# A change to a kernel

A Trainium2 kernel in raw Bass. Each change is traced through the code before it is run; then its result is given, and at the end why.

## The inputs

From the reference program:

~~~python
kernel_name = 'mk_decoder_postln_d1_seqx_r8_1a380c'
~~~

The reference program's inputs, by name, type and shape:

~~~text
x: float32 [2, 256, 512]
ctx_4096: float32 [2, 512, 512]
L0_attn_in_proj_w: float32 [18560, 512]
L0_attn_conv_w: float32 [10240, 1, 4]
L0_attn_conv_b: float32 [10240]
L0_attn_dt_bias: float32 [128]
L0_attn_D: float32 [128]
L0_attn_norm_w: float32 [8192]
L0_attn_out_proj_w: float32 [512, 8192]
L0_xattn_Wq_w: float32 [512, 512]
L0_xattn_Wq_b: float32 [512]
L0_xattn_Wk_w: float32 [512, 512]
L0_xattn_Wk_b: float32 [512]
L0_xattn_fn_w: float32 [512]
L0_xattn_qn_w: float32 [512]
L0_xattn_kn_w: float32 [512]
L0_ffn_qweight_gu: uint32 [64, 2752]
L0_ffn_qzeros_gu: uint32 [4, 344]
L0_ffn_scales_gu: float32 [4, 2752]
L0_ffn_g_idx_gu: int32 [512]
L0_ffn_qweight_down: uint32 [172, 512]
L0_ffn_qzeros_down: uint32 [10, 64]
L0_ffn_scales_down: float32 [10, 512]
L0_ffn_g_idx_down: int32 [1376]
~~~

## The kernel

This version passes the check below. Parts that the changes do not touch are left out, as marked.

~~~python
from contextlib import ExitStack
import numpy as np
import concourse.bass as bass
from concourse import mybir
ALU = mybir.AluOpType
ACT = mybir.ActivationFunctionType
F32 = mybir.dt.float32
F32R = mybir.dt.float32r
BF16 = mybir.dt.bfloat16
P = 128
BATCH, SEQ, HID = 2, 256, 512
TOK = BATCH * SEQ
KT = HID // P
TT = TOK // P
HEADS, HEAD_DIM, STATE, GROUPS, TAPS = 128, 64, 128, 8, 4
# ... lines 16 to 18 left out
BLK = 3 * P
# ... lines 20 to 24 left out
CHUNKS = [(c, min(c + 512, 2 * FF)) for c in range(0, 2 * FF, 512)]
FTILES = [(HID * b + k, min(P, (FF - HID * b) // KT)) for b in range(3) for k in range(KT)]
LN_EPS, GATE_EPS, RMS_EPS = 1e-5, 1e-5, 1e-6
def reach(eng, sem, value):
    if not (isinstance(value, int) and value <= 0):
        eng.wait_ge(sem, value)
def split_product(nc, out, w_hi, w_lo, x_hi, x_lo, first, last, extra=False):
    pairs = ((w_hi, x_hi), (w_hi, x_lo), (w_lo, x_hi))
    for n, (w, x) in enumerate(pairs):
# ... lines 34 to 36 left out
def mamba(nc, ctx, dram, out_acc, feat, k_t, ident, neg_half):
    sem = lambda name: ctx.enter_context(nc.semaphore(name))
# ... lines 39 to 55 left out
    ld_w = [sem("ld_w0"), sem("ld_w1")]
    ld_rows = [sem(f"ld_rows{q}") for q in range(4)]
    with ExitStack() as part:
        sb = lambda name, shape, dt=F32: part.enter_context(nc.sbuf_tensor(name, shape, dt))
        xt = sb("xt", [P, KT, TOK])
        d_row = sb("d_row", [P, HEADS])
# ... lines 62 to 69 left out
        dexp = sb("dexp", [P, TOK])
        dln = sb("dln", [P, TOK])
        dpos = sb("dpos", [P, TOK])
        dt_h = sb("dt_h", [P, TOK])
        cs = sb("cs", [P, TOK])
        dsum, da, rest1, rest2 = dpos, dabs, dexp, dln
        tables = {"gu": (4, 2 * FF, 86), "dn": (10, HID, P)}
        flat, flat_rest, flat3, packed, nibbles, zeros = {}, {}, {}, {}, {}, {}
        for m, (groups, cols, parts) in tables.items():
            n = groups * cols // P
            flat[m] = sb(f"flat_{m}", [P, n])
            flat_rest[m] = sb(f"flat_rest_{m}", [P, 2, n])
            flat3[m] = sb(f"flat3_{m}", [P, 3, n], BF16)
            words = groups * cols // PACK // parts
            packed[m] = sb(f"packed_{m}", [parts, words], mybir.dt.uint32)
            nibbles[m] = sb(f"nibbles_{m}", [parts, PACK * words], mybir.dt.uint32)
            zeros[m] = sb(f"zeros_{m}", [parts, PACK * words], BF16)
        ld_tab, tab_s, tab_out = sem("ld_tab"), {m: sem(f"tab_{m}") for m in tables}, sem("tab_out")
        wk = sb("wk", [P, KT, HID])
        rows = sb("k_rows", [P, 3, HID])
        neg_half8 = sb("neg_half8", [P, 8])
        ssf, msf, rf = sb("ssf", [P, 8]), sb("msf", [P, 8]), sb("rf", [P, 8])
        ssk, msk, rk = sb("ssk", [P, 8]), sb("msk", [P, 8]), sb("rk", [P, 8])
        fn = sb("fn", [P, 2, HID])
        src_t = sb("src_t", [P, 2, KT, P])
        kb = sb("kb", [P, 2, HID])
        scratch = sb("scratch", [P, HID], BF16)
        mov6 = sb("mov6", [P, 6, TOK], BF16)
        sta6 = sb("sta6", [P, 6, TOK], BF16)
        pre = sb("pre", [P, 2, TOK])
        v = sb("v", [P, 2, TOK])
        th = sb("th", [P, 2, TOK])
        bc = sb("bc", [P, 2, 2, TOK])
        ld_const, ld_out, ld_dt = sem("ld_const"), sem("ld_out"), sem("ld_dt")
        ld_x = [sem(f"ld_x{kt}") for kt in range(KT)]
        ld_side = [sem("ld_side_b"), sem("ld_side_c")]
        x_hi_s, x_lo_s, dt_split, dt_mm, small = [sem(n) for n in "x_hi_s x_lo_s dt_split dt_mm small_s".split()]
        side_hi, side_lo, side_mm = sem("side_hi"), sem("side_lo"), sem("side_mm")
# ... lines 108 to 114 stand in the diff
        consts = ((neg_half8, "neg_half8"), (neg_a, "neg_a"), (dt_bias, "dt_bias"), (ident, "ident"), (conv_w, "conv_w"),
                  (conv_b, "conv_b"), (mask, "mask"), (norm_w, "norm_w"),
                  (ones_row, "ones_row"), (neg_half, "neg_half"), (ones2, "ones2"))
        all_consts = 16 * (len(consts) + 1)
        def over_groups(eng, step):
            step(0, 0)
            step(1, 1)
            with eng.Fori(2, GROUPS - 2, 2) as g:
                step(g, 0)
                step(g + 1, 1)
            step(GROUPS - 2, 0)
            step(GROUPS - 1, 1)
        with nc.Block() as block:
            @block.sync
            def _(sp):
# ... lines 130 to 135 stand in the diff
                        reach(sp, side_lo, 2 * g + s - 1)
# ... lines 137 to 150 stand in the diff
                    sp.wait_ge(tab_s[m], 5 + PACK + 1)
                    for r in range(3):
                        sp.dma_start(dram[f"scale3_{m}"][r].rearrange("(p n) -> p n", p=P), flat3[m][:, r, :])\
                            .then_inc(tab_out, 16)
                    sp.dma_start(dram[f"zero_{m}"].rearrange("(p n) -> p n", p=zeros[m].shape[0]), zeros[m][:])\
                        .then_inc(tab_out, 16)
                for n in range(2):
                    sp.dma_start(raw_main[:, n, :], dram["w_main"][n]).then_inc(ld_w[n], 16)
                sp.wait_ge(dt_dve, 14)
                sp.dma_start(dram["mov_rows"], mov6[:]).then_inc(rows_out, 16)
                sp.dma_start(dram["sta_rows"], sta6[:]).then_inc(rows_out, 16)
                sp.wait_ge(rows_out, 32)
                for q in range(4):
                    for dst, src in ((mov, "mov_rows"), (sta, "sta_rows")):
                        sp.dma_start(dst[32 * q:32 * q + 6, :, :],
                                     dram[src][4 * q:4 * q + 4].rearrange("h r t -> r h t")).then_inc(ld_rows[q], 16)
                sp.wait_ge(ld_out, 16)
                sp.wait_ge(tab_out, 16 * 8)
            @block.tensor
            def _(pe):
                def project(bank, k):
                    for kt in range(KT):
                        ks = slice(kt * P, kt * P + P)
                        ins = split_product(nc, banks[bank][:], w_hi[:, k, ks], w_lo[:, k, ks], x_hi[:, kt, :],
                                            x_lo[:, kt, :], kt == 0, kt == KT - 1)
                    return ins
                def scores(g, buf):
                    reach(pe, bc_s, 2 * g + 2)
                    reach(pe, cb_s, 2 * g)
                    for b in range(BATCH):
                        o = b * SEQ
                        nc.tensor.matmul(banks[2 + b][:, 0:SEQ], bc[:, buf, 0, o:o + P], bc[:, buf, 1, o:o + SEQ],
                                         start=True, stop=True)
                        nc.tensor.matmul(banks[2 + b][:, SEQ:BLK], bc[:, buf, 0, o + P:o + SEQ],
                                         bc[:, buf, 1, o + P:o + SEQ], start=True, stop=True).then_inc(cb_mm, 1)
                def transpose_features(buf):
                    for kt in range(KT):
                        ins = nc.tensor.transpose(banks[5][:, kt * P:kt * P + P], fn[:, buf, kt * P:kt * P + P],
                                                  ident[:])
                    ins.then_inc(k_tr, 1)
                def keys(g, buf):
                    reach(pe, k_src, g + 1)
                    reach(pe, k_b, g)
                    for kt in range(KT):
                        ins = nc.tensor.matmul(banks[6][:], src_t[:, buf, kt, :], wk[:, kt, :], start=(kt == 0),
                                               stop=(kt == KT - 1))
                    ins.then_inc(k_mm, 1)
                def transpose_keys(g, buf):
                    reach(pe, k_n, g + 1)
                    reach(pe, k_out, g)
                    for kt in range(KT):
                        ins = nc.tensor.transpose(banks[7][:, kt * P:kt * P + P], kb[:, buf, kt * P:kt * P + P],
                                                  ident[:])
                    ins.then_inc(k_tr2, 1)
                pe.wait_ge(dt_split, 2)
                for kt in range(KT):
                    pe.wait_ge(x_lo_s, kt + 1)
                    ks = slice(kt * P, kt * P + P)
                    ins = split_product(nc, banks[4][:], w_hi[:, 2, ks], w_lo[:, 2, ks], x_hi[:, kt, :],
                                        x_lo[:, kt, :], kt == 0, kt == KT - 1)
                ins.then_inc(dt_mm, 1)
                def step(g, buf):
                    for s in range(2):
                        reach(pe, side_hi, 2 * g + s + 1)
                        reach(pe, side_lo, 2 * g + s + 1)
                        reach(pe, pre_s, 2 * g + s - 1)
                        project(s, s).then_inc(side_mm, 1)
                        if s == 0 and not (isinstance(g, int) and g <= 1):
                            transpose_keys(g - 2, buf)
                    if isinstance(g, int) and g == 0:
                        pe.wait_ge(ld_const, all_consts)
                        pe.wait_ge(dt_dve, 3)
                        for t in range(TT):
                            nc.tensor.transpose(banks[4][:, t * P:t * P + P], dt_h[:, t * P:t * P + P], ident[:])\
                                .then_inc(dt_tr, 1)
                        pe.wait_ge(ld_wk, 64)
                    reach(pe, f_n, g + 1)
                    reach(pe, k_src, g)
                    transpose_features(buf)
                    if not (isinstance(g, int) and g == 0):
                        scores(g - 1, 1 - buf)
                    keys(g, buf)
                over_groups(pe, step)
                transpose_keys(GROUPS - 2, 0)
                scores(GROUPS - 1, 1)
# ... lines 236 to 244 stand in the diff
                    act.wait_ge(ld_x[kt], 16)
                    nc.scalar.activation(x_hi[:, kt, :], xt[:, kt, :], ACT.Copy).then_inc(x_hi_s, 1)
                def halve(g, s):
                    reach(act, ld_side[s], 16 * g + 16)
                    reach(act, side_mm, 2 * g + s - 1)
                    nc.scalar.activation(w_hi[:, s, :], raw[:, s, :], ACT.Copy).then_inc(side_hi, 1)
                def take_scores(g):
                    for b in range(BATCH):
                        reach(act, cb_mm, 2 * g + b + 1)
                        nc.scalar.activation(cb[:, bass.ds(g, 1), b, :].rearrange("p a n -> p (a n)"),
                                             banks[2 + b][:, 0:BLK], ACT.Copy).then_inc(cb_s, 1)
                halve(0, 0)
                halve(0, 1)
                act.wait_ge(ld_const, all_consts)
                act.wait_ge(dt_mm, 1)
                nc.scalar.activation(dabs[:], banks[4][:], ACT.Abs, bias=dt_bias[:]).then_inc(dt_act, 1)
                act.wait_ge(dt_act, 1)
# ... lines 262 to 273 stand in the diff
                                         ACT.Copy).then_inc(k_out, 1)
                def square_keys(g, buf):
                    reach(act, k_b, g + 1)
                    act.wait_ge(f_sq, 8)
                    reach(act, k_sq, g)
                    nc.scalar.activation(scratch[:], kb[:, buf, :], ACT.Square, accum_out=ssk[:, bass.ds(g, 1)])\
                        .then_inc(k_sq, 1)
                def step(g, buf):
                    m = 2 * g
                    for s in range(2):
                        reach(act, side_mm, m + s + 1)
                        reach(act, v_s, 8 * g - 1 + s)
                        nc.scalar.activation(pre[:, s, :], banks[s][:], ACT.Copy).then_inc(pre_s, 1)
                        if not (isinstance(g, int) and g == GROUPS - 1):
                            halve(g + 1, s)
                        if s == 0 and not (isinstance(g, int) and g == 0):
                            square_keys(g - 1, 1 - buf)
# ... lines 291 to 297 stand in the diff
                    def tanh(s):
                        reach(act, v_s, 8 * g + 7 + s)
                        reach(act, bc_s, m + s - 1)
                        nc.scalar.activation(th[:, s, :], v[:, s, :], ACT.Tanh).then_inc(th_s, 1)
                    reach(act, k_tr, g + 1)
                    reach(act, k_mm, g - 1)
                    nc.scalar.activation(src_t[:, buf].rearrange("p a b -> p (a b)"), banks[5][:], ACT.Copy)\
# ... lines 305 to 310 stand in the diff
                square_keys(GROUPS - 1, 1)
                take_keys(GROUPS - 2)
                take_scores(GROUPS - 1)
                take_keys(GROUPS - 1)
            @block.vector
            def _(dve):
                dve.wait_ge(dt_split, 1)
                nc.vector.tensor_tensor(w_lo[:, 2, :], raw[:, 2, :], w_hi[:, 2, :].bitcast(F32), ALU.subtract)\
                    .then_inc(dt_split, 1)
                for kt in range(KT):
                    dve.wait_ge(x_hi_s, kt + 1)
                    nc.vector.tensor_tensor(x_lo[:, kt, :], xt[:, kt, :], x_hi[:, kt, :].bitcast(F32),
                                            ALU.subtract).then_inc(x_lo_s, 1)
                def halve(g, s):
                    reach(dve, ld_side[s], 16 * g + 16)
                    reach(dve, side_hi, 2 * g + s + 1)
                    reach(dve, side_mm, 2 * g + s - 1)
                    nc.vector.tensor_tensor(w_lo[:, s, :], raw[:, s, :], w_hi[:, s, :].bitcast(F32), ALU.subtract)\
                        .then_inc(side_lo, 1)
                halve(0, 0)
                halve(0, 1)
                dve.wait_ge(ld_const, all_consts)
                nc.vector.tensor_scalar(conv_w[:], conv_w[:], 0.5, None, ALU.mult).then_inc(small, 1)
                nc.vector.tensor_scalar(conv_b[:], conv_b[:], 0.5, None, ALU.mult).then_inc(small, 1)
                nc.vector.tensor_copy(d_col[0:64, :], d_row[0:64, 0:HEADS:2]).then_inc(small, 1)
                nc.vector.tensor_copy(d_col[64:P, :], d_row[64:P, 1:HEADS:2]).then_inc(small, 1)
                nc.vector.tensor_copy(ident16[:], ident[:]).then_inc(small, 1)
                for half in range(2):
                    nc.vector.tensor_copy(mask16[:, half, :], mask[:]).then_inc(small, 1)
                dve.wait_ge(small, 7)
                dve.wait_ge(dt_act, 1)
                nc.vector.tensor_scalar(dpos[:], banks[4][:], dt_bias[:], 0.0, ALU.add, ALU.max).then_inc(dt_dve, 1)
                dve.wait_ge(dt_act, 3)
                dve.wait_ge(dt_dve, 1)
                nc.vector.tensor_tensor(dsum[:], dpos[:], dln[:], ALU.add).then_inc(dt_dve, 1)
                dve.wait_ge(dt_dve, 2)
                nc.vector.tensor_scalar(dt_h[:], dsum[:], 0.001, 100.0, ALU.max, ALU.min).then_inc(dt_dve, 1)
                def split_table(m):
                    done, f, rest, parts = tab_s[m], flat[m], flat_rest[m], flat3[m]
                    nc.vector.tensor_copy(parts[:, 0, :], f[:]).then_inc(done, 1)
                    dve.wait_ge(done, 1)
                    nc.vector.tensor_tensor(rest[:, 0, :], f[:], parts[:, 0, :], ALU.subtract).then_inc(done, 1)
                    dve.wait_ge(done, 2)
                    nc.vector.tensor_copy(parts[:, 1, :], rest[:, 0, :]).then_inc(done, 1)
                    dve.wait_ge(done, 3)
                    nc.vector.tensor_tensor(rest[:, 1, :], rest[:, 0, :], parts[:, 1, :], ALU.subtract)\
                        .then_inc(done, 1)
                    dve.wait_ge(done, 4)
                    nc.vector.tensor_copy(parts[:, 2, :], rest[:, 1, :]).then_inc(done, 1)
                    for r in range(PACK):
                        nc.vector.tensor_scalar(nibbles[m][:, r::PACK], packed[m][:], 4 * r, 15,
# ... lines 362 to 370 stand in the diff
                    nc.vector.scalar_tensor_tensor(out=fn[:, buf, :],
                                                   in0=feat[:, bass.ds(g, 1), :].rearrange("p a n -> p (a n)"),
                                                   scalar=rf[:, bass.ds(g, 1)], in1=rows[:, 0, :], op0=ALU.mult,
                                                   op1=ALU.mult).then_inc(f_n, 1)
                def bias_keys(g, buf):
                    reach(dve, k_mm, g + 1)
                    reach(dve, k_tr2, g - 1)
                    reach(dve, k_n, g - 1)
                    nc.vector.tensor_tensor(kb[:, buf, :], banks[6][:], rows[:, 2, :], ALU.add).then_inc(k_b, 1)
                def mean_keys(g):
                    reach(dve, k_sq, g + 1)
                    nc.vector.tensor_scalar(msk[:, bass.ds(g, 1)], ssk[:, bass.ds(g, 1)], 1.0 / HID, RMS_EPS,
                                            ALU.mult, ALU.add).then_inc(k_ms, 1)
                def scale_keys(g, buf):
                    reach(dve, k_b, g + 1)
                    reach(dve, k_rs, g + 1)
                    nc.vector.scalar_tensor_tensor(out=kb[:, buf, :], in0=kb[:, buf, :], scalar=rk[:, bass.ds(g, 1)],
                                                   in1=rows[:, 1, :], op0=ALU.mult, op1=ALU.mult).then_inc(k_n, 1)
                def step(g, buf):
# ... lines 390 to 395 stand in the diff
                        col = TILES + GROUPS * s + g
                        reach(dve, pre_s, m + s + 1)
                        reach(dve, th_s, m + s - 1)
                        reach(dve, bc_s, m + s - 1)
                        w = conv_w[:, bass.ds(col, 1), TAPS - 1:TAPS].rearrange("p a b -> p (a b)")
                        nc.vector.tensor_scalar(v[:, s, :], pre[:, s, :], w, conv_b[:, bass.ds(col, 1)], ALU.mult,
# ... lines 402 to 407 stand in the diff
                            conv_tap(nc, k, v[:, s, :], pre[:, s, :], conv_w, TILES + GROUPS * s + g)\
                                .then_inc(v_s, 1)
                    if before_last:
                        halve(g + 1, 1)
                    if after_first:
# ... lines 413 to 419 stand in the diff
                        decay()
                    if isinstance(g, int) and g == 1:
# ... lines 422 to 427 stand in the diff
                    for s in range(2):
                        reach(dve, th_s, m + s + 1)
                        nc.vector.scalar_tensor_tensor(out=bc[:, buf, s, :], in0=th[:, s, :], scalar=1.0,
                                                       in1=v[:, s, :], op0=ALU.add, op1=ALU.mult).then_inc(bc_s, 1)
                def decay():
                    dve.wait_ge(ones_set, 2)
                    dve.wait_ge(dt_dve, 3)
                    nc.vector.tensor_scalar(da[:], dt_h[:], neg_a[:], None, ALU.mult).then_inc(dt_dve, 1)
                    dve.wait_ge(dt_dve, 4)
                    for b in range(BATCH):
                        o = b * SEQ
                        nc.vector.tensor_tensor_scan(cs[:, o:o + SEQ], ones_row[:], da[:, o:o + SEQ], 0.0,
                                                     ALU.mult, ALU.add).then_inc(dt_dve, 1)
                    dve.wait_ge(dt_dve, 6)
                    nc.vector.tensor_copy(mov6[:, 0, :], cs[:]).then_inc(dt_dve, 1)
                    dve.wait_ge(dt_dve, 7)
                    nc.vector.tensor_tensor(rest1[:], cs[:], mov6[:, 0, :], ALU.subtract).then_inc(dt_dve, 1)
                    dve.wait_ge(dt_dve, 8)
                    nc.vector.tensor_copy(mov6[:, 2, :], rest1[:]).then_inc(dt_dve, 1)
                    dve.wait_ge(dt_dve, 9)
                    nc.vector.tensor_tensor(rest2[:], rest1[:], mov6[:, 2, :], ALU.subtract).then_inc(dt_dve, 1)
                    dve.wait_ge(dt_dve, 10)
                    nc.vector.tensor_copy(mov6[:, 4, :], rest2[:]).then_inc(dt_dve, 1)
                    dve.wait_ge(dt_dve, 11)
                    for r in range(3):
                        nc.vector.tensor_scalar(sta6[:, 2 * r + 1, :], mov6[:, 2 * r, :], -1.0, None, ALU.mult)\
                            .then_inc(dt_dve, 1)
                over_groups(dve, step)
                bias_keys(GROUPS - 1, 1)
                mean_keys(GROUPS - 1)
                scale_keys(GROUPS - 1, 1)
            @block.gpsimd
            def _(pool):
# ... lines 461 to 468 stand in the diff
                        .then_inc(k_rs, 1)
                def step(g, buf):
                    if not (isinstance(g, int) and g == 0):
                        root(g - 1)
                    reach(pool, f_n, g + 1)
                    nc.gpsimd.tensor_copy(feat[:, bass.ds(g, 1), :].rearrange("p a n -> p (a n)"), fn[:, buf, :])\
                        .then_inc(f_keep, 1)
                over_groups(pool, step)
                root(GROUPS - 1)
    with ExitStack() as part:
        main_loop(nc, ctx, part, dram, out_acc, dict(
            x_hi=x_hi, x_lo=x_lo, ident=ident, ident16=ident16, mask16=mask16, ones2=ones2, neg_half=neg_half,
            conv_w=conv_w, conv_b=conv_b, norm_w=norm_w, d_col=d_col, dt_tok=dt_tok, cb=cb, banks=banks,
            raw=raw_main, mov=mov, sta=sta, ld_w=ld_w, ld_rows=ld_rows))
    keep.close()
def conv_tap(nc, k, v, pre, conv_w, col):
    v3 = v.rearrange("p (b t) -> p b t", b=BATCH)
    p3 = pre.rearrange("p (b t) -> p b t", b=BATCH)
    w = conv_w[:, bass.ds(col, 1), TAPS - 1 - k:TAPS - k].rearrange("p a b -> p (a b)")
    return nc.vector.scalar_tensor_tensor(out=v3[:, :, k:], in0=p3[:, :, 0:SEQ - k], scalar=w, in1=v3[:, :, k:],
                                          op0=ALU.mult, op1=ALU.add)
def main_loop(nc, ctx, part, dram, out_acc, t):
    sb = lambda name, shape, dt=F32: part.enter_context(nc.sbuf_tensor(name, shape, dt))
    sem = lambda name: ctx.enter_context(nc.semaphore(name))
    x_hi, x_lo, ident, ident16, mask16 = t["x_hi"], t["x_lo"], t["ident"], t["ident16"], t["mask16"]
    conv_w, conv_b, norm_w, d_col, dt_tok, cb = (t["conv_w"], t["conv_b"], t["norm_w"], t["d_col"], t["dt_tok"],
                                                 t["cb"])
    banks = t["banks"]
    acc, bank_in, bank_seg, bank_y = banks[0:4], banks[4], banks[5:7], banks[7]
    raw, mov, sta, ld_w, ld_rows = t["raw"], t["mov"], t["sta"], t["ld_w"], t["ld_rows"]
    w_hi = sb("m_w_hi", [P, 2, 2 * HID], F32R)
    w_lo = sb("m_w_lo", [P, 2, 2 * HID], F32R)
    raw_o = sb("m_raw_o", [P, 2, HID])
    o_hi = sb("m_o_hi", [P, 2, HID], F32R)
    o_lo = sb("m_o_lo", [P, 2, HID], F32R)
    gate_th = sb("m_gate_th", [P, 2, TOK])
    gate = sb("m_gate", [P, 4, TOK])
    pre = sb("m_pre", [P, 2, TOK])
# ... lines 507 to 522 left out
    S = {n: sem("s_" + n) for n in names}
    ld_o = [sem("ld_o0"), sem("ld_o1")]
# ... lines 525 to 536 left out
    with nc.Block() as block:
        @block.sync
        def _(sp):
# ... lines 540 to 551 left out
            def load_rows(g, q):
                reach(sp, S["seg"], 4 * (8 * (g - 1) + 2 * q + 2))
                for dst, src in ((mov, "mov_rows"), (sta, "sta_rows")):
                    sp.dma_start(dst[32 * q:32 * q + 6, :, :],
# ... lines 556 to 571 left out
        def _(pe):
            def project(half, buf):
                for kt in range(KT):
                    ks = slice(half * HID + kt * P, half * HID + kt * P + P)
# ... lines 576 to 595 left out
            def scan(g, j):
# ... lines 597 to 602 left out
                for b in range(BATCH):
                    for s in range(2):
                        for h in range(2):
                            lo = 0 if s == 0 else SEQ
                            ins = nc.tensor.matmul(
                                bank_y[64 * h:64 * h + 64, b * SEQ + s * P:(b + 1) * SEQ],
                                x_tok[:, j % 2, 2 * b + s, 64 * h:64 * h + 64],
                                sc[:, j % 2, 2 * h + b, lo:lo + SEQ - s * P],
                                start=(s == 0), stop=(s == 1), skip_group_check=True)
                ins.then_inc(S["y_mm"], 1)
            def out_project(g, j, tts):
# ... lines 614 to 619 left out
                for tt in tts:
                    if j == 0:
                        reach(pe, S["acc_out"], 4 * g + tt + 1)
                    ts = slice(tt * P, tt * P + P)
# ... lines 624 to 627 left out
            def step(g, j, A, T, U, O):
                p = 8 * g + j
                if A:
# ... lines 631 to 633 left out
                    if isinstance(p, int) and p == 1:
# ... lines 635 to 671 left out
        def _(act):
# ... lines 673 to 689 left out
            def step(g, j, A, T, U, O):
# ... lines 691 to 730 left out
                if A and not (isinstance(g, int) and g == GROUPS - 1 and j >= 6):
# ... lines 732 to 734 left out
        def _(dve):
# ... lines 736 to 742 left out
            def scores(g, j, u, halves=(0, 1)):
# ... lines 744 to 749 left out
                for s in halves:
                    lo, hi = ((0, SEQ), (SEQ, BLK))[s]
                    ins = nc.vector.scalar_tensor_tensor(
                        out=sc[:, j % 2, u, lo:hi], in0=ex[:, u, lo:hi],
                        scalar=dt_tok[:, 2 * b + s, bass.ds(16 * g + 2 * j + h, 1)],
                        in1=cb[:, bass.ds(g, 1), b, lo:hi].rearrange("p a n -> p (a n)"), op0=ALU.mult, op1=ALU.mult)
# ... lines 756 to 758 left out
            def silu(n, j):
# ... lines 760 to 762 left out
                nc.vector.scalar_tensor_tensor(out=xs[:, j % 4, :], in0=th[:, j % 2, :], scalar=1.0,
                                               in1=v[:, j % 2, :], op0=ALU.add, op1=ALU.mult)\
                    .then_inc(S["x_silu"], 1)
            def take_sums(g):
# ... lines 767 to 769 left out
                nc.vector.tensor_scalar(ms[:], bank_y[:, 0:2 * TT:2], 1.0 / (INTER // GROUPS), 4 * GATE_EPS,
                                        ALU.mult, ALU.add).then_inc(S["ms"], 1)
            def add_group(g, tts):
                reach(dve, S["rstd"], g + 2)
                reach(dve, S["o_mm"], 8 * g + 8)
                for tt in tts:
                    reach(dve, S["acc_out"], 4 * g + tt + 1)
                    nc.vector.scalar_tensor_tensor(out=out_acc[:, tt, :], in0=acc[tt][:],
                                                   scalar=rstd[:, tt:tt + 1], in1=out_acc[:, tt, :],
                                                   op0=ALU.mult, op1=ALU.add).then_inc(S["acc_out"], 1)
            def step(g, j, A, T, U, O):
                p = 8 * g + j
                og, oj = lag(g, j, 4)
                closing = oj == 7 and not (isinstance(og, int) and og < 0)
# ... lines 784 to 786 left out
                if A and not (isinstance(g, int) and g == GROUPS - 1 and j == 7):
# ... lines 788 to 790 left out
                if A:
                    reach(dve, S["gate_th"], p + 1)
                    reach(dve, S["y_g"], p - 3)
                    nc.vector.scalar_tensor_tensor(out=gate[:, j % 4, :], in0=gate_th[:, j % 2, :], scalar=1.0,
                                                   in1=bank_in[:], op0=ALU.add, op1=ALU.mult)\
# ... lines 796 to 800 left out
                if U:
# ... lines 802 to 805 left out
                    nc.vector.scalar_tensor_tensor(out=y1[:], in0=xs[:, uj % 4, :], scalar=d_col[:, bass.ds(n, 1)],
                                                   in1=bank_y[:], op0=ALU.mult, op1=ALU.add).then_inc(S["y_a"], 1)
# ... lines 808 to 811 left out
                if U:
# ... lines 813 to 815 left out
                    nc.vector.tensor_tensor(yg[:, uj % 2, :], y1[:], gate[:, uj % 4, :], ALU.mult)\
# ... lines 817 to 819 left out
                    nc.vector.scalar_tensor_tensor(out=y_lo[:, uj % 2, :], in0=yg[:, uj % 2, :],
                                                   scalar=norm_w[:, bass.ds(n, 1)],
                                                   in1=y_hi[:, uj % 2, :].bitcast(F32), op0=ALU.mult,
# ... lines 823 to 843 left out
        def _(pool):
            def step(g, j, A, T, U, O):
                og, oj = lag(g, j, 4)
                if oj == 7 and not (isinstance(og, int) and og < 0):
                    root(og)
                if U:
# ... lines 850 to 856 left out
                    if uj == 1:
                        reach(pool, S["ss_mm"], ug)
                        nc.gpsimd.tensor_tensor(sqa[:], sq[:, 0, :], sq[:, 1, :], ALU.add).then_inc(S["sq_sum"], 2)
                    elif uj >= 2:
                        reach(pool, S["sq_sum"], n)
                        nc.gpsimd.tensor_tensor(sqa[:], sqa[:], sq[:, uj % 2, :], ALU.add).then_inc(S["sq_sum"], 1)
            def root(g):
# ... lines 864 to 866 left out
                nc.gpsimd.tensor_tensor(rstd[:], ms[:], t["neg_half"][:], ALU.pow).then_inc(S["rstd"], 1)
# ... lines 868 to 870 left out
def normalize_rows(nc, S, dve, x, tt, stats, mv, var, mean_done):
# ... lines 872 to 875 left out
    nc.vector.tensor_scalar(var[:, tt:tt + 1], mv[:, tt, 1:2], LN_EPS, None, ALU.add).then_inc(S["ln"], 1)
def twice(rows):
    return rows.unsqueeze(1).broadcast_to([rows.shape[0], 2, rows.shape[1]])
def one_hot(nc, dve, done, idx_i, idx_f, wrap, hot, group, groups):
    nc.vector.tensor_copy(idx_f, idx_i).then_inc(done, 1)
    dve.wait_ge(done, 1)
    nc.vector.tensor_scalar(wrap, idx_f, 0.0, float(groups), ALU.is_lt, ALU.mult).then_inc(done, 1)
    dve.wait_ge(done, 2)
    nc.vector.tensor_tensor(wrap, idx_f, wrap, ALU.add).then_inc(done, 1)
# ... lines 885 to 888 left out
def attention(nc, ctx, dram, x, feat, k_t, ident, neg_half, keep):
    sem = lambda name: ctx.enter_context(nc.semaphore(name))
    with ExitStack() as part:
        sb = lambda name, shape, dt=F32: part.enter_context(nc.sbuf_tensor("a_" + name, shape, dt))
        banks = [part.enter_context(nc.psum_tensor(f"a_bank{i}", [P, 512], F32)) for i in range(8)]
# ... lines 894 to 896 left out
        rows = sb("rows", [P, 2, HID])
# ... lines 898 to 929 left out
        S = {n: sem("a_" + n) for n in names}
        HALF = CHUNKS[1][1]
        ld_q = [sem("a_ld_q0"), sem("a_ld_q1")]
        items = [(c, kt) for c in range(len(CHUNKS)) for kt in range(KT)]
        UNPACKS = len(items) // (TT + 2)
        with nc.Block() as block:
            @block.sync
            def _(sp):
                sp.dma_start(gi, dram["gi_gu"].partition_broadcast(12)).then_inc(S["ldi"], 16)
# ... lines 939 to 943 left out
                for r, name in enumerate(("qn_w", "bq")):
                    sp.dma_start(rows[:, r, :], dram[name].partition_broadcast(P)).then_inc(S["ldc"], 16)
                sp.dma_start(wq[:], dram["wq_t"]).then_inc(S["ldw"], 16)
                for half, cols in enumerate((slice(0, HALF), slice(HALF, 2 * FF))):
# ... lines 948 to 951 left out
            def _(pe):
# ... lines 953 to 992 left out
                def attend(t):
# ... lines 994 to 996 left out
                    for kt in range(KT):
                        ins = nc.tensor.matmul(bank_row[:], ex_t[:, t % 2, kt, :], feat[:, 4 * (t // 2) + kt, :],
                                               start=(kt == 0), stop=(kt == KT - 1))
                    ins.then_inc(S["att"], 1)
                def gather(i):
                    c, kt = items[i]
                    lo, hi = CHUNKS[c]
                    reach(pe, S["dq_w"], i - 1)
                    nc.tensor.matmul(bank_scale[i % 2][:, 0:hi - lo], hot[:, kt:HID:KT], sc_gu[:, lo:hi],
                                     start=True, stop=True).then_inc(S["gs"], 1)
                    nc.tensor.matmul(bank_zero[i % 2][:, 0:hi - lo], hot[0:4, kt:HID:KT], z_gu[:, lo:hi],
# ... lines 1008 to 1029 left out
            def _(act):
# ... lines 1031 to 1055 left out
                def high(i):
                    c, kt = items[i]
                    lo, hi = CHUNKS[c]
                    act.wait_ge(S["dq_w"], i + 1)
                    nc.scalar.activation(gu_hi[:, kt, lo:hi], w_gu[:, i % 2, 0:hi - lo], ACT.Copy)\
# ... lines 1061 to 1077 left out
            def _(dve):
# ... lines 1079 to 1084 left out
                nc.vector.tensor_scalar(var[:], mv[:, :, 1], LN_EPS, None, ALU.add).then_inc(S["ln"], 1)
                dve.wait_ge(S["rln"], 1)
                for t in range(TT):
                    nc.vector.tensor_scalar(x[:, t, :], x[:, t, :], mv[:, t, 0:1], rln[:, t:t + 1],
                                            ALU.subtract, ALU.mult).then_inc(S["x1"], 1)
                dve.wait_ge(S["ldi"], 32)
                one_hot(nc, dve, S["hot"], gi, gf, wrap, hot[:], group[:], 4)
                def bias(t):
                    dve.wait_ge(S["proj"], t + 1)
                    reach(dve, S["tr_q"], t - 1)
                    nc.vector.tensor_tensor(qb[:, t % 2, :], bank_row[:], rows[:, 1, :], ALU.add)\
                        .then_inc(S["qb"], 1)
                def mean_square(t):
                    dve.wait_ge(S["ssq"], t + 1)
                    nc.vector.tensor_scalar(msq[:, t:t + 1], ssq[:, t:t + 1], 1.0 / HID, RMS_EPS, ALU.mult,
                                            ALU.add).then_inc(S["msq"], 1)
                def scale(t):
                    dve.wait_ge(S["rq"], t + 1)
                    nc.vector.scalar_tensor_tensor(out=qb[:, t % 2, :], in0=qb[:, t % 2, :], scalar=rq[:, t:t + 1],
                                                   in1=rows[:, 0, :], op0=ALU.mult, op1=ALU.mult)\
                        .then_inc(S["qn"], 1)
                def maximum(t):
# ... lines 1107 to 1110 left out
                    nc.vector.tensor_scalar(nmax[:, t:t + 1], smax[:, t:t + 1], -float(HID) ** -0.5, None,
                                            ALU.mult).then_inc(S["nmax"], 1)
                def add_attention(t):
# ... lines 1114 to 1118 left out
                    nc.vector.scalar_tensor_tensor(out=x[:, t, :], in0=bank_row[:], scalar=rsum[:, t:t + 1],
                                                   in1=x[:, t, :], op0=ALU.mult, op1=ALU.add)\
# ... lines 1121 to 1123 left out
                def normalize(t):
                    dve.wait_ge(S["rln"], t + 2)
                    nc.vector.tensor_scalar(x[:, t, :], x[:, t, :], mv[:, t, 0:1], rln[:, t:t + 1],
                                            ALU.subtract, ALU.mult).then_inc(S["y"], 1)
                def unpack(i):
                    c, kt = items[i]
                    lo, hi = CHUNKS[c]
                    w = hi - lo
                    dve.wait_ge(ld_q[hi > HALF], 32)
                    reach(dve, S["dq_dif"], i)
                    nc.vector.tensor_scalar(nib[:, 0:w], q_gu[:, lo:hi], shifts[:, kt:kt + 1], 15,
# ... lines 1135 to 1143 left out
                    nc.vector.tensor_tensor(w_gu[:, i % 2, 0:w], dif[:, 0:w], bank_scale[i % 2][:, 0:w], ALU.mult)\
# ... lines 1145 to 1165 left out
            def _(pool):
                def low(i):
                    c, kt = items[i]
                    lo, hi = CHUNKS[c]
                    pool.wait_ge(S["dq_hi"], i + 1)
                    nc.gpsimd.tensor_tensor(gu_lo[:, kt, lo:hi], w_gu[:, i % 2, 0:hi - lo],
                                            gu_hi[:, kt, lo:hi].bitcast(F32), ALU.subtract)\
                        .then_inc(S["dq_lo"], 1)
                def root_variance(t):
                    pool.wait_ge(S["ln"], 2 * TT + 1 + 3 * (t + 1))
                    nc.gpsimd.tensor_tensor(rln[:, t:t + 1], var[:, t:t + 1], neg_half[:, 0:1], ALU.pow)\
                        .then_inc(S["rln"], 1)
                pool.wait_ge(S["ln"], 2 * TT + 1)
                nc.gpsimd.tensor_tensor(rln[:], var[:], neg_half[:], ALU.pow).then_inc(S["rln"], 1)
                pool.wait_ge(S["x1"], TT)
                for s in range(TT + 2):
# ... lines 1182 to 1184 left out
                    if s < TT:
                        pool.wait_ge(S["msq"], s + 1)
                        nc.gpsimd.tensor_tensor(rq[:, s:s + 1], msq[:, s:s + 1], neg_half[:, 0:1], ALU.pow)\
# ... lines 1188 to 1192 left out
def feed_forward(nc, ctx, dram, x, feat, k_t, ident, neg_half, keep):
    sem = lambda name: ctx.enter_context(nc.semaphore(name))
    gu_hi, gu_lo = keep["gu_hi"], keep["gu_lo"]
    NF = len(FTILES)
    with ExitStack() as part:
        sb = lambda name, shape, dt=F32: part.enter_context(nc.sbuf_tensor("f_" + name, shape, dt))
        banks = [part.enter_context(nc.psum_tensor(f"f_bank{i}", [P, 512], F32)) for i in range(8)]
# ... lines 1200 to 1206 left out
        gate_th, gate, h, w_dn = (feat[:, 2 * n:2 * n + 2, :] for n in range(4))
# ... lines 1208 to 1223 left out
        S = {n: sem("f_" + n) for n in names}
        def columns(t, base, f):
            lo, m = FTILES[f]
            return t[..., base + lo:base + lo + KT * (m - 1) + 1:KT]
        with nc.Block() as block:
            @block.sync
            def _(sp):
                sp.dma_start(gi, dram["gi_dn"].partition_broadcast(30)).then_inc(S["ldi"], 16)
# ... lines 1232 to 1246 left out
            def _(pe):
# ... lines 1248 to 1264 left out
                def down(f):
# ... lines 1266 to 1268 left out
                    for tt in range(TT):
                        rows = slice(tt * P, tt * P + P)
                        ins = split_product(nc, out_bank[tt][:], h_hi[0:m, b, rows], h_lo[0:m, b, rows],
# ... lines 1272 to 1294 left out
            def _(act):
# ... lines 1296 to 1298 left out
                for f, (_, m) in enumerate(FTILES):
# ... lines 1300 to 1310 left out
            def _(dve):
# ... lines 1312 to 1318 left out
                for f, (_, m) in enumerate(FTILES):
# ... lines 1320 to 1322 left out
                    nc.vector.scalar_tensor_tensor(out=gate[0:m, b, :], in0=gate_th[0:m, b, :], scalar=1.0,
                                                   in1=bank_gate[0:m, :], op0=ALU.add, op1=ALU.mult)\
# ... lines 1325 to 1336 left out
                    nc.vector.tensor_tensor(w_dn[0:m, b, :], dif[0:m, :], bank_scale[0:m, :], ALU.mult)\
# ... lines 1338 to 1342 left out
                    nc.vector.scalar_tensor_tensor(out=h[0:m, b, :], in0=gate[0:m, b, :], scalar=0.5,
                                                   in1=bank_up[0:m, :], op0=ALU.mult, op1=ALU.mult)\
                        .then_inc(S["h"], 1)
                def normalize(tt):
                    dve.wait_ge(S["rln"], tt + 1)
                    nc.vector.tensor_scalar(x[:, tt, :], x[:, tt, :], mv[:, tt, 0:1], rln[:, tt:tt + 1],
                                            ALU.subtract, ALU.mult).then_inc(S["y"], 1)
                for tt in range(TT):
                    dve.wait_ge(S["dn"], tt + 1)
                    nc.vector.tensor_tensor(x[:, tt, :], out_bank[tt][:], x[:, tt, :], ALU.add).then_inc(S["xo"], 1)
# ... lines 1353 to 1358 left out
            def _(pool):
                for f, (_, m) in enumerate(FTILES):
# ... lines 1361 to 1367 left out
                for tt in range(TT):
                    pool.wait_ge(S["ln"], 3 * tt + 3)
                    nc.gpsimd.tensor_tensor(rln[:, tt:tt + 1], var[:, tt:tt + 1], neg_half[:, 0:1], ALU.pow)\
                        .then_inc(S["rln"], 1)
def build(nc, dram):
    with ExitStack() as ctx:
        x = ctx.enter_context(nc.sbuf_tensor("x_rows", [P, TT, HID], F32))
        feat = ctx.enter_context(nc.sbuf_tensor("feat", [P, 8, HID], F32))
        k_t = ctx.enter_context(nc.sbuf_tensor("k_t", [P, KT, 8 * P], F32))
        ident = ctx.enter_context(nc.sbuf_tensor("ident", [P, P], F32))
        neg_half = ctx.enter_context(nc.sbuf_tensor("neg_half", [P, TT], F32))
        mamba(nc, ctx, dram, x, feat, k_t, ident, neg_half)
        keep = {name: ctx.enter_context(nc.sbuf_tensor(name, [P, KT, 2 * FF], F32R)) for name in ("gu_hi", "gu_lo")}
        attention(nc, ctx, dram, x, feat, k_t, ident, neg_half, keep)
        feed_forward(nc, ctx, dram, x, feat, k_t, ident, neg_half, keep)
def layouts(inputs):
# ... lines 1384 to 1397 left out
    a["D"] = f("L0_attn_D").reshape(HEADS)
# ... lines 1399 to 1404 left out
    a["ctx_tok"] = ctx.transpose(1, 0, 2)
    for name, key in (("wk_t", "Wk_w"), ("wq_t", "Wq_w")):
        a[name] = f("L0_xattn_" + key).T.reshape(KT, P, HID).transpose(1, 0, 2)
    for name, key in (("fn_w", "fn_w"), ("kn_w", "kn_w"), ("qn_w", "qn_w"), ("bk", "Wk_b"), ("bq", "Wq_b")):
# ... lines 1409 to 1418 left out
    a["neg_half8"] = np.full((P, 8), -0.5, np.float32)
# ... lines 1420 to 1425 left out
    arrays, dram = {}, {}
    for name, a in layouts(inputs).items():
        arrays[f"in_{name}"] = a
        dram[name] = nc.dram_tensor(f"in_{name}", a.shape, mybir.dt.from_np(a.dtype), kind="ExternalInput").ap()
# ... lines 1430 to 1438 left out
~~~

## The check

Each version is built for the chip and then run in the instruction-level simulator with its race detector on. The run must end, and the outputs must be finite and agree with the reference within bounds. A version can fail by a data race, a semaphore race, a deadlock, NaN or inf, wrong values, a read of memory that it has not written, or a refusal by the build. The simulator fills memory that was never written with NaN and refuses most reads of bytes that still belong to an earlier tile.

## Change 1, to the kernel above

~~~diff
--- before.py
+++ after.py
@@ -108,7 +108,8 @@
         dt_act, dt_dve, dt_tr, rows_out = sem("dt_act"), sem("dt_dve"), sem("dt_tr"), sem("rows_out")
         pre_s, v_s, th_s, bc_s, cb_mm, cb_s = (sem("side_pre"), sem("side_v"), sem("side_th"), sem("side_bc"),
                                                sem("cb_mm"), sem("cb_s"))
-        ld_feat, ld_wk, ones_set = sem("ld_feat"), sem("ld_wk"), sem("ones_set")
+        ld_feat = [sem("ld_feat0"), sem("ld_feat1")]
+        ld_wk, ones_set = sem("ld_wk"), sem("ones_set")
         f_sq, f_ms, f_rs, f_n, f_keep = sem("f_sq"), sem("f_ms"), sem("f_rs"), sem("f_n"), sem("f_keep")
         k_tr, k_src, k_mm, k_b, k_sq, k_ms, k_rs, k_n, k_tr2, k_out = [sem("k_" + n) for n in (
             "tr src mm b sq ms rs n tr2 out").split()]
@@ -130,6 +131,10 @@
                 sp.dma_start(raw[:, 2, :], dram["w_side"][2 * GROUPS]).then_inc(ld_dt, 16)
                 for kt in range(KT):
                     sp.dma_start(xt[:, kt, :], dram["xt"][:, kt, :]).then_inc(ld_x[kt], 16)
+                def constants():
+                    for dst, name in consts:
+                        sp.dma_start(dst[:], dram[name]).then_inc(ld_const, 16)
+                    sp.dma_start(d_row[:], dram["D"].partition_broadcast(P)).then_inc(ld_const, 16)
                 def step(g, _):
                     for s in range(2):
                         reach(sp, side_hi, 2 * g + s - 1)
@@ -137,14 +142,16 @@
                         src = dram["w_side"][bass.ds(2 * g + s, 1)].rearrange("a p n -> p (a n)")
                         sp.dma_start(raw[:, s, :], src).then_inc(ld_side[s], 16)
                     if isinstance(g, int) and g == 0:
+                        constants()
+                        sp.dma_start(feat[:, 0:2, :], dram["ctx_tok"][:, 0:2, :]).then_inc(ld_feat[0], 16)
+                    if isinstance(g, int) and g == 1:
+                        sp.dma_start(wk[:], dram["wk_t"]).then_inc(ld_wk, 16)
+                        for n, name in enumerate(("fn_w", "kn_w", "bk")):
+                            sp.dma_start(rows[:, n, :], dram[name].partition_broadcast(P)).then_inc(ld_wk, 16)
+                        sp.dma_start(feat[:, 2:8, :], dram["ctx_tok"][:, 2:8, :]).then_inc(ld_feat[1], 16)
                         for m in tables:
                             sp.dma_start(flat[m][:], dram[f"sc_{m}"]).then_inc(ld_tab, 16)
                             sp.dma_start(packed[m][:], dram[f"qz_{m}"]).then_inc(ld_tab, 16)
-                        sp.dma_start(feat[:], dram["ctx_tok"]).then_inc(ld_feat, 16)
-                        sp.dma_start(wk[:], dram["wk_t"]).then_inc(ld_wk, 16)
-                        for n, name in enumerate(("fn_w", "kn_w", "bk")):
-                            sp.dma_start(rows[:, n, :], dram[name].partition_broadcast(P)).then_inc(ld_wk, 16)
-                    if isinstance(g, int) and g == 1:
                         sp.dma_start(out_acc[:], dram["x_tok"]).then_inc(ld_out, 16)
                 over_groups(sp, step)
                 for m in tables:
@@ -236,9 +243,6 @@
                 transpose_keys(GROUPS - 1, 1)
             @block.scalar
             def _(act):
-                for dst, name in consts:
-                    act.dma_start(dst[:], dram[name]).then_inc(ld_const, 16)
-                act.dma_start(d_row[:], dram["D"].partition_broadcast(P)).then_inc(ld_const, 16)
                 act.wait_ge(ld_dt, 16)
                 nc.scalar.activation(w_hi[:, 2, :], raw[:, 2, :], ACT.Copy).then_inc(dt_split, 1)
                 for kt in range(KT):
@@ -262,12 +266,13 @@
                 nc.scalar.activation(dexp[:], dabs[:], ACT.Exp, scale=-1.0).then_inc(dt_act, 1)
                 act.wait_ge(dt_act, 2)
                 nc.scalar.activation(dln[:], dexp[:], ACT.Ln, bias=1.0).then_inc(dt_act, 1)
-                def square_features():
-                    act.wait_ge(ld_feat, 16)
-                    for n in range(8):
+                def square_features(part, tiles):
+                    act.wait_ge(ld_feat[part], 16)
+                    for n in range(*tiles):
                         reach(act, f_sq, n)
                         nc.scalar.activation(scratch[:], feat[:, n, :], ACT.Square, accum_out=ssf[:, n:n + 1])\
                             .then_inc(f_sq, 1)
+                square_features(0, (0, 2))
                 def take_keys(g):
                     reach(act, k_tr2, g + 1)
                     nc.scalar.activation(k_t[:, :, bass.ds(g * P, P)], banks[7][:].rearrange("p (a b) -> p a b", a=KT),
@@ -291,7 +296,6 @@
                     if not (isinstance(g, int) and g <= 1):
                         take_keys(g - 2)
                     if isinstance(g, int) and g == 0:
-                        square_features()
                         act.wait_ge(dt_tr, TT)
                         nc.scalar.activation(dt_tok[:].rearrange("p a b -> p (a b)"), banks[4][:], ACT.Copy)\
                             .then_inc(dt_act, 1)
@@ -305,6 +309,8 @@
                         .then_inc(k_src, 1)
                     tanh(0)
                     tanh(1)
+                    if isinstance(g, int) and g == 0:
+                        square_features(1, (2, 8))
                     if not (isinstance(g, int) and g == 0):
                         take_scores(g - 1)
                 over_groups(act, step)
@@ -362,9 +368,10 @@
                                                 ALU.logical_shift_right, ALU.bitwise_and).then_inc(done, 1)
                     dve.wait_ge(done, 5 + PACK)
                     nc.vector.tensor_scalar(zeros[m][:], nibbles[m][:], 1.0, None, ALU.add).then_inc(done, 1)
-                def mean_features():
-                    dve.wait_ge(f_sq, 8)
-                    nc.vector.tensor_scalar(msf[:], ssf[:], 1.0 / HID, RMS_EPS, ALU.mult, ALU.add).then_inc(f_ms, 1)
+                def mean_features(lo, hi):
+                    dve.wait_ge(f_sq, hi)
+                    nc.vector.tensor_scalar(msf[:, lo:hi], ssf[:, lo:hi], 1.0 / HID, RMS_EPS, ALU.mult, ALU.add)\
+                        .then_inc(f_ms, 1)
                 def normalize_features(g, buf):
                     reach(dve, k_tr, g - 1)
                     reach(dve, f_keep, g - 1)
@@ -390,6 +397,8 @@
                     m = 2 * g
                     after_first = not (isinstance(g, int) and g == 0)
                     before_last = not (isinstance(g, int) and g == GROUPS - 1)
+                    if isinstance(g, int) and g == 1:
+                        mean_features(2, 8)
                     if after_first:
                         bias_keys(g - 1, 1 - buf)
                     for s in range(2):
@@ -402,6 +411,8 @@
                                                 ALU.add).then_inc(v_s, 1)
                         if before_last and s == 0:
                             halve(g + 1, 0)
+                        if s == 0 and not after_first:
+                            mean_features(0, 2)
                     for k in range(1, TAPS):
                         for s in range(2):
                             dve.wait_ge(v_s, 8 * g + 2 * k + s - 1)
@@ -413,7 +424,6 @@
                         mean_keys(g - 1)
                         scale_keys(g - 1, 1 - buf)
                     else:
-                        mean_features()
                         dve.wait_ge(f_rs, 1)
                         dve.wait_ge(ld_wk, 64)
                         normalize_features(0, 0)
@@ -422,6 +432,7 @@
                         dve.wait_ge(ld_tab, 64)
                         for which in tables:
                             split_table(which)
+                        dve.wait_ge(f_rs, 2)
                     if before_last:
                         normalize_features(g + 1, 1 - buf)
                     reach(dve, cb_mm, 2 * (g - 1))
@@ -461,8 +472,10 @@
                 nc.gpsimd.memset(mov6[:], 1.0).then_inc(ones_set, 1)
                 nc.gpsimd.memset(sta6[:], 1.0).then_inc(ones_set, 1)
                 pool.wait_ge(ld_const, all_consts)
-                pool.wait_ge(f_ms, 1)
-                nc.gpsimd.tensor_tensor(rf[:], msf[:], neg_half8[:], ALU.pow).then_inc(f_rs, 1)
+                for n, tiles in enumerate((slice(0, 2), slice(2, 8))):
+                    pool.wait_ge(f_ms, n + 1)
+                    nc.gpsimd.tensor_tensor(rf[:, tiles], msf[:, tiles], neg_half8[:, tiles], ALU.pow)\
+                        .then_inc(f_rs, 1)
                 def root(g):
                     reach(pool, k_ms, g + 1)
                     nc.gpsimd.tensor_tensor(rk[:, bass.ds(g, 1)], msk[:, bass.ds(g, 1)], neg_half8[:, 0:1], ALU.pow)\
~~~

### Trace

1. The hunks in order:
- Semaphores: `ld_feat` becomes a list of two; `ld_wk` and `ones_set` keep their names.
- SP `constants()`: the const loads and `d_row`, onto `ld_const`.
- SP step: g=0 issues constants and `feat[:, 0:2, :]`; g=1 issues `wk`, `rows`, `feat[:, 2:8, :]`, the tables and `out_acc`.
- ACT: its const DMAs go.
- ACT: `square_features(part, tiles)`, first called before the steps for tiles 0 and 1.
- ACT step 0: the old call goes; a call for tiles 2 to 7 comes after `tanh(1)`.
- DVE: `mean_features(lo, hi)` works on column ranges of `msf` and `ssf`.
- DVE: `mean_features(2, 8)` opens step 1; `mean_features(0, 2)` sits in step 0 after `halve(1, 0)`; the old call goes.
- DVE: `dve.wait_ge(f_rs, 2)` in step 1 after `split_table`.
- Pool: two `pow` instructions on `rf[:, 0:2]` and `rf[:, 2:8]`, gated by `f_ms` 1 and 2.

2. Constants. `all_consts = 16 * (len(consts) + 1)` is 16*12 = 192, and `constants()` issues 11 + 1 DMAs of 16, so 192 again. Readers wait for the whole total: ACT before `dabs`, DVE before `conv_w`, PE before the `ident` transposes, Pool before `neg_half8`. Could a reader pass on a partial count? All waits ask for 192, the full sum, which fits the Trainium skill's DMA page: only the full increment means that the data landed. Closed.

3. Does the move of constants to SP make a cycle? In step 0 the waits are `side_hi` and `side_lo` at -1 and 0, which `reach` skips. SP therefore issues raw 0, raw 1, constants and `feat[0:2]` without waiting on anything in the printed lines. ACT's `halve(0, 0)` and `halve(0, 1)` need only the raw loads and stand before ACT's `ld_const` wait. Closed.

4. SP step 1 asks `side_hi` and `side_lo` for 1, then 2. `side_hi` 2 comes from ACT `halve(0, 1)`, and `side_lo` 2 from DVE `halve(0, 1)`. Both stand before the `ld_const` waits and before any `ld_wk` or `ld_feat` wait. So the loads moved to g=1 are issued whatever step 0 does on the other engines. `ld_wk` sums to 16 + 3*16 = 64, matching `wait_ge(ld_wk, 64)` on PE and DVE. `ld_tab` gets four DMAs, 64, matching DVE step 1. `ld_feat[0]` and `ld_feat[1]` get one DMA each, and the waits ask for 16.

5. Squares. The first call waits `ld_feat[0]`, then n=0 (no wait) and n=1 (`f_sq` 1), leaving `f_sq` = 2. The second call runs n=2 with `reach(act, f_sq, 2)` through n=7 with 7, leaving 8. Are the writes of `scratch` ordered? Each square waits for its predecessor's increment, and `square_keys(0, 0)` has `act.wait_ge(f_sq, 8)`. ACT alone increments `f_sq`, in order. DVE's wait for 2 can be met only by the completions of n=0 and n=1, and its wait for 8 only by all eight. There are no competing increments.

6. First half of the norm. DVE step 0, s=0: the `v` instruction needs `pre_s` 1, which needs `side_mm` 1. `halve(1, 0)` needs raw 0 reloaded (`ld_side[0]` 32, from SP step 1), `side_hi` 3 from ACT step 0, and `side_mm` 1. ACT reaches step 0 after squares 0 and 1, which need only `ld_feat[0]`. Then `mean_features(0, 2)` finds `f_sq` >= 2, writes `msf[:, 0:2]` and sets `f_ms` = 1. Pool writes `rf[:, 0:2]`, `f_rs` = 1. DVE waits `f_rs` 1 and `ld_wk` 64, then `normalize_features(0, 0)` reads `rf` column 0. The end of DVE step 0 runs `normalize_features(1, 1)`, which reads column 1. Is column 1 covered by `f_rs` 1? The slice is 0:2, so it is. `feat[:, 1, :]` arrived under `ld_feat[0]`, ordered through `f_sq`, `f_ms` and `f_rs`.

7. Pool now waits `f_ms` 2 before its first `step`. Does anything needed to reach `f_ms` 2 depend on `f_keep` or `k_rs`? In DVE step 0, `normalize_features(0, 0)` and `(1, 1)` ask `f_keep` for -1 and 0, both skipped. `decay` needs `ones_set` 2, from the memsets ahead of the `pow`. The `bc` writes need `th_s` 1 and 2, given by ACT's tanh calls. ACT reaches them after `dt_tr` TT (PE waits `ld_const` and `dt_dve` 3, all met before the steps) and `k_tr` 1 (PE waits `ld_wk` 64 and `f_n` 1). The tanh calls precede the second square call, so DVE's `th_s` waits do not depend on `ld_feat[1]`. DVE enters step 1 and waits `f_sq` 8, which ACT gives after tanh with `ld_feat[1]` from step 4. Then `f_ms` = 2. No cycle.

8. DVE step 1 onward. `bias_keys(0, 0)` needs `k_mm` 1: PE `keys(0)` needs `k_src` 1, which ACT gives before tanh. ACT step 1 runs `square_keys(0, 0)` on `k_b` 1 and `f_sq` 8. DVE `mean_keys(0)` gives `k_ms` 1. Pool, past `f_ms` 2, copies `fn` buffer 0 on `f_n` 1, and `root(0)` in its step 1 gives `k_rs` 1 for `scale_keys(0, 0)`. Then `f_rs` 2, then `normalize_features(2, 0)` with `k_tr` 1 and `f_keep` 1, both already supplied. The `f_keep` 1 copy comes before `root(0)` in Pool's order, so it does not wait on DVE's later work.

9. Middle and last trips. At g=2 in the loop DVE normalizes group 3, and at g=6 group 7; both read `rf` columns inside 2:8, behind the single `f_rs` 2 wait. The dynamic steps contain none of the new branches, since each tests `isinstance(g, int)`. At g=7 `before_last` is false. The `f_keep`, `k_tr` and `f_n` counts per step are unchanged.

10. Overlaps made by the split. The `feat[:, 2:8, :]` DMA may be in flight while ACT reads `feat` 0:2: disjoint bytes. Pool's copy into `feat[:, 0, :]` follows `f_n` 1, itself behind `f_sq` 2, so the square of tile 0 is over; tile 1 likewise under `f_n` 2. Could a late DMA overwrite Pool's result? The second DMA does not touch tiles 0 and 1. DVE writes `msf[:, 2:8]` while Pool may read `msf[:, 0:2]`, and ACT writes `ssf[:, 2]` while DVE reads `ssf[:, 0:2]`: disjoint columns. Pool's two `pow` instructions share no written bytes, so the skill's warning on consecutive Pool instructions across cores does not bite.

11. Operands. The `pow` slices are [P, 2] and [P, 6] F32 on all three operands in SBUF, legal for Pool; `ssf[:, lo:hi]` and `msf[:, lo:hi]` match in shape. `ctx_tok` has the shape of `feat`, so 0:2 and 2:8 cover all eight tiles. SBUF is unchanged, and one semaphore is added.

12. Nothing found fails. The riskiest new access is DVE's read of `rf` and `feat` for group 2, closed by `dve.wait_ge(f_rs, 2)` behind `f_ms` 2, `f_sq` 8 and `ld_feat[1]`. The next risk, Pool blocked at `f_ms` 2, is closed by `mean_features(2, 8)` standing first in DVE step 1. The forecast is a pass.

Verdict before the run: it passes the check (chance of passing: 93 in 100).

### Result

The version passed the check.

## Why change 1 passed

A near version deadlocked:

~~~text
DeadlockException: Deadlock detected!
simulate(): machine quiescent with 21 timeline(s) still parked — deadlock:
  core 0 I-1001: parked on SemWait { wait: SyncWait { sync_type: semaphore, id: 152, ant_name: Some("k_rs"), wait_mode: sem_ge_imm, wait_value: Some(1), wait_reg: None }, receive_overhead_ns: 7 }
  core 0 I-1462: parked on SemWait { wait: SyncWait { sync_type: semaphore, id: 142, ant_name: Some("f_ms"), wait_mode: sem_ge_imm, wait_value: Some(2), wait_reg: None }, receive_overhead_ns: 35 }
[cut]
~~~

From that version to this one:

~~~diff
--- before.py
+++ after.py
@@ -398,4 +398,6 @@
                     after_first = not (isinstance(g, int) and g == 0)
                     before_last = not (isinstance(g, int) and g == GROUPS - 1)
+                    if isinstance(g, int) and g == 1:
+                        mean_features(2, 8)
                     if after_first:
                         bias_keys(g - 1, 1 - buf)
@@ -428,5 +430,4 @@
                         decay()
                     if isinstance(g, int) and g == 1:
-                        mean_features(2, 8)
                         dve.wait_ge(ld_tab, 64)
                         for which in tables:
~~~

The change makes Pool wait for `f_ms` 2, `pool.wait_ge(f_ms, n + 1)` with n = 1, before its first `step`. Only there, in step 1, does `root(0)` give `k_rs` 1. The second `f_ms` increment must therefore stand on DVE ahead of anything that needs `k_rs`.

Here `mean_features(2, 8)` stands first in DVE step 1, before `bias_keys(0, 0)`. It needs only `f_sq` 8, which ACT gives by `square_features(1, (2, 8))` at the end of its tanh work in step 0. The feature load behind it is issued by SP after `side_hi` and `side_lo` 2, given early. Pool then passes and runs its copies and `root(0)`.

In the near version the call stood after `scale_keys(g - 1, 1 - buf)`, whose `reach(dve, k_rs, g + 1)` asks for `k_rs` 1. DVE waited for Pool's `root(0)` and Pool for DVE's `mean_features(2, 8)`. The message prints both waits: `k_rs` at 1 and `f_ms` at 2. The rest of the message is cut; that the first is DVE's and the second Pool's follows from the code.

The deciding rule comes from the code: each engine's waits block what follows them in its own stream, so an increment must precede a wait that depends on it. The message confirms the cycle.

On a chip. No chip run of this version is shown, and a pass in the simulator leaves that open.

The trace in hindsight. Steps 7 and 8 decided it: Pool's wait on `f_ms` 2 traced to DVE's first act in step 1, then `root(0)` to `scale_keys(0, 0)`. Step 12 named that placement.

Step 10 is false in "DVE writes `msf[:, 2:8]` while Pool may read `msf[:, 0:2]`": DVE has already passed `dve.wait_ge(f_rs, 1)`, so that read is over. It is false too in "ACT writes `ssf[:, 2]` while DVE reads `ssf[:, 0:2]`": ACT gets there only after `k_tr` 1, which follows `f_n` 1, `f_rs` 1 and `f_ms` 1. The columns are disjoint anyway, so the finding stands.

The pass settles the doubt about a cycle in the simulator.

To carry over. When one producer step is split in two and another engine waits for both halves before its main loop, check that the second half's increment stands ahead of every wait in its own stream that depends on that loop.
